# A change to a kernel

A Trainium2 kernel in raw Bass. Each change is traced through the code before it is run; then its result is given, and at the end why.

## The inputs

From the reference program:

~~~python
kernel_name = 'mk_decoder_postln_d2_seqx_r2_49fa31'
~~~

The reference program's inputs, by name, type and shape:

~~~text
x: float32 [2, 2048, 512]
ctx_1024: float32 [2, 77, 512]
L0_attn_A: float32 [512, 16, 16]
L0_attn_Bp: float32 [512, 16]
L0_attn_Cp: float32 [512, 16]
L0_attn_Dp: float32 [512]
L0_attn_Wg: float32 [512, 512]
L0_attn_bg: float32 [512]
L0_attn_gamma: float32 [512]
L0_attn_beta: float32 [512]
L0_xattn_Wk: float32 [512, 512]
L0_xattn_Wv: float32 [512, 512]
L0_xattn_bv: float32 [512]
L0_xattn_Wq: float32 [512, 512]
L0_xattn_bq: float32 [512]
L0_xattn_Wo: float32 [512, 512]
L0_xattn_bo: float32 [512]
L0_ffn_w_gate: float32 [1536, 512]
L0_ffn_w_up: float32 [1536, 512]
L0_ffn_w_down: float32 [512, 1536]
L1_attn_in_proj_w: float32 [2048, 512]
L1_attn_conv_w: float32 [1024, 1, 4]
L1_attn_conv_b: float32 [1024]
L1_attn_x_proj_w: float32 [33, 1024]
L1_attn_dt_proj_w: float32 [1024, 1]
L1_attn_dt_proj_b: float32 [1024]
L1_attn_A_log: float32 [16]
L1_attn_D: float32 [1024]
L1_attn_out_proj_w: float32 [512, 1024]
L1_attn_ln_g: float32 [1024]
L1_attn_ln_b: float32 [1024]
L1_xattn_Wq: float32 [512, 512]
L1_xattn_bq: float32 [512]
L1_xattn_Wk: float32 [512, 512]
L1_xattn_bk: float32 [512]
L1_xattn_Wv: float32 [512, 512]
L1_xattn_bv: float32 [512]
L1_xattn_Wo: float32 [512, 512]
L1_xattn_bo: float32 [512]
L1_ffn_rhs: float32 [512, 512]
~~~

## The kernel

This version passes the check below. Parts that the changes do not touch are left out, as marked.

~~~python
from contextlib import ExitStack
import numpy as np
import concourse.bass as bass
from concourse import mybir
ALU = mybir.AluOpType
ACT = mybir.ActivationFunctionType
AX = mybir.AxisListType
F32 = mybir.dt.float32
BF16 = mybir.dt.bfloat16
B, L, D = 2, 2048, 512
T = B * L
P = 128
# ... lines 13 to 54 left out
    NS = 4
# ... lines 56 to 437 left out
def ssm_stage(nc, xgp, keep, hp_d, mask, ygp):
# ... lines 439 to 441 left out
    with ExitStack() as ctx:
# ... lines 443 to 482 left out
        def _(pool):
# ... lines 484 to 498 left out
            def outputs(i):
                for u in range(2):
                    pool.wait_ge(ymm[u], 1 + i)
                    expand(nc.gpsimd, ob[:, u], keep["ck"][:, groups(i, u)], msk[:]).then_inc(obx[u], 1)
            inputs(0)
            for i in range(NP):
                for l in range(LV):
                    level(i, l)
                    if l == 3:
                        outputs(i)
# ... lines 509 to 1229 left out
NS = 16
# ... lines 1231 to 1504 left out
            def dts(m, cs):
                for c in cs:
                    i = m * CB + c
                    dve.wait_ge(ln, 1 + i + 1)
                    dve.wait_ge(pt1, 1 + i + 1)
                    nc.vector.tensor_tensor(lb[:, i % LB], lb[:, i % LB], V[:, m % 2, c], ALU.add).then_inc(ds, 1)
                for c in cs:
                    i = m * CB + c
                    dve.wait_ge(ds, 1 + i + 1)
                    nc.vector.tensor_scalar(Wm[:, m % 2, c], lb[:, i % LB], 1e-4, 10.0, ALU.max, ALU.min).then_inc(dtk, 1)
            def gather_bounds():
                dve.wait_ge(xr_, 1 + 2 * NB)
                dve.wait_ge(umd, 1 + 2 * NB)
                dve.wait_ge(bq, 2)
                nc.vector.tensor_reduce(q3[0:1, 0:1], xmx[0:1], AX.X, ALU.max).then_inc(bq, 1)
                nc.vector.tensor_scalar(xmn[:], xmn[:], -1.0, None, ALU.mult).then_inc(bv, 1)
                dve.wait_ge(bv, 2)
                nc.vector.tensor_reduce(q3[0:1, 1:2], xmn[0:1], AX.X, ALU.max).then_inc(bq, 1)
                nc.vector.tensor_tensor(xmx[:], xmx[:], xmn[:], ALU.max).then_inc(bv, 1)
                nc.vector.tensor_reduce(um[:], mxu[:].rearrange("p n c -> p c n"), AX.X, ALU.max).then_inc(bv, 1)
                dve.wait_ge(bv, 4)
                nc.vector.tensor_scalar(xmx[:], xmx[:], isb[:, 0:1], None, ALU.mult).then_inc(ak, 1)
                dve.wait_ge(ak, 3)
                nc.vector.tensor_reduce(q3[0:NX, 2:3], xmx[:], AX.X, ALU.max).then_inc(bq, 1)
            def bounds():
                dve.wait_ge(br, 4)
                nc.vector.tensor_scalar(vb[:, 0], wd[:], r3[:, 0:1], None, ALU.mult).then_inc(ak, 1)
                nc.vector.tensor_scalar(vb[:, 1], wd[:], r3[:, 1:2], -1.0, ALU.mult, ALU.mult).then_inc(ak, 1)
                dve.wait_ge(ak, 5)
                nc.vector.tensor_tensor(vb[:, 0], vb[:, 0], vb[:, 1], ALU.max).then_inc(ak, 1)
                dve.wait_ge(ak, 6)
                nc.vector.tensor_tensor(vb[:, 0], vb[:, 0], bd[:], ALU.add).then_inc(bv, 1)
                nc.vector.tensor_scalar(slow[:], slow[:], -1.0, 1e-30, ALU.mult, ALU.max).then_inc(nok, 1)
                dve.wait_ge(nok, 6)
                nc.vector.reciprocal(slow[:], slow[:]).then_inc(nok, 1)
                dve.wait_ge(nok, 7)
                dve.wait_ge(bl, 3)
                nc.vector.tensor_scalar(eb[:], vb[:, 1], 1.00001, 1e-4, ALU.mult, ALU.max).then_inc(ak, 1)
                dve.wait_ge(ak, 7)
                nc.vector.tensor_scalar(eb[:], eb[:], 10.0, None, ALU.min).then_inc(ak, 1)
                dve.wait_ge(ak, 8)
                nc.vector.scalar_tensor_tensor(out=hb_[:, 0], in0=eb[:], scalar=slow[:, 0:1], in1=um[:], op0=ALU.add, op1=ALU.mult).then_inc(ak, 1)
                nc.vector.tensor_tensor(hb_[:, 1], eb[:], um[:], ALU.mult).then_inc(ak, 1)
                dve.wait_ge(ak, 10)
                nc.vector.tensor_reduce(viol[:, 0:2], hb_[:], AX.X, ALU.max).then_inc(ak, 1)
                dve.wait_ge(ak, 11)
                nc.vector.tensor_scalar(viol[:, 0:1], viol[:, 0:1], r3[:, 2:3], 99.9, ALU.mult, ALU.is_gt).then_inc(ak, 1)
                nc.vector.tensor_scalar(viol[:, 1:2], viol[:, 1:2], r3[:, 2:3], 9.99, ALU.mult, ALU.is_gt).then_inc(ak, 1)
                nc.vector.tensor_scalar(viol[:, 2:3], fast[:], -1.999, None, ALU.is_lt).then_inc(ak, 1)
                dve.wait_ge(ak, 14)
            for n in range(NB):
                m, l = n - 1, n - 2
                if n == NB // B:
                    dve.wait_ge(cv, 1 + n * CB)
                    nc.vector.memset(xi[:, n % 2, :, 0:3], 0.0).then_inc(hz, 1)
                    dve.wait_ge(hz, 2)
                for c in range(CB):
                    conv(n, c)
                    if l >= 0 and c in (0, 1, 2):
                        dts(l, ((0, 1), (4, 5), (6, 7))[c])
                        if c == 0:
                            dts(l, (2, 3))
                    if m >= 0 and c in (3, 4):
                        largest_u(m, c - 3)
                    if m >= 0 and c == 5:
                        extremes(m)
            for c in range(0, CB, 2):
                dts(NB - 2, (c, c + 1))
            largest_u(NB - 1, 0)
            largest_u(NB - 1, 1)
            extremes(NB - 1)
            gather_bounds()
            for c in range(CB):
                dts(NB - 1, (c,))
            bounds()
I32 = mybir.dt.int32
EXP_LOW = 2.0611536224385579e-09
TC = 1024
def scan_stage(nc, keepA, viol, ident, win_t, dt_d, w_d, xd_d, xt_d, y_d, z_d):
    NCH = T // TC
# ... lines 1585 to 1590 stand in the diff
        idn = s.sb("idn", [P, P])
        Bm, Cm = s.sb("Bm", [P, NS, TC]), s.sb("Cm", [P, NS, TC])
        dt, w = s.sb("dt", [P, 2, TC]), s.sb("w", [P, 2, TC])
        X = s.sb("X", [P, RX, TC])
        Z = s.sb("Z", [P, RZ, TC])
        H = s.sb("H", [P, TC])
        xz, wz, zo = s.sb("xz", [P, KD, TB]), s.sb("wz", [P, KD, P]), s.sb("zo", [P, TB])
        yo = s.sb("yo", [P, TC])
        hc = s.sb("hc", [P, CU])
        tmp = s.sb("tmp", [P, 1])
        fl, fa, fi = s.sb("fl", [P, 1]), s.sb("fa", [P, 1]), s.sb("fi", [P, 1], I32)
        A = s.ps("A", [P, 2, TC])
        yp = s.ps("yp", [P, TC])
        zp = s.ps("zp", [P, 2, TB])
        cst, f1, f2, f3, ex, db, sn, cd, yev, yst, zm, zev, zst, seen = [
            s.sem(n) for n in ("cst", "f1", "f2", "f3", "ex", "db", "sn", "cd", "yev", "yst", "zm", "zev", "zst", "seen")]
        cp, mm, hcs = s.sem("cp", free=2), s.sem("mm", free=RZ), s.sem("hcs", free=8)
        bc = [s.sem(f"bc{n}") for n in range(NS)]
        din = [s.sem(f"din{n}") for n in range(2)]
        xin, wzi = [[s.sem(f"{n}{q}") for q in range(KD)] for n in ("xin", "wzi")]
        s.start()
        block = ctx.enter_context(nc.Block())
        def place(k):
# ... lines 1614 to 1622 stand in the diff
        UZ = 8
        NT = NU_ // UZ
        @block.sync
        def _(sp):
            sp.dma_start(idn[:], ident).then_inc(cst, 16)
            def load_dt_w(j):
                i, c = divmod(j, CB)
                cols = slice(i * TC, (i + 1) * TC)
                sp.dma_start(dt[:, j % 2], dt_d[c * P:(c + 1) * P, cols]).then_inc(din[j % 2], 16)
                sp.dma_start(w[:, j % 2], w_d[c * P:(c + 1) * P, cols]).then_inc(din[j % 2], 16)
            def load_b_c(i, n):
                cols = slice(i * TC, (i + 1) * TC)
                sp.dma_start(Bm[:, n], xd_d[1 + n:2 + n, cols].partition_broadcast(P)).then_inc(bc[n], 16)
                sp.dma_start(Cm[:, n], xd_d[1 + NS + n:2 + NS + n, cols].partition_broadcast(P)).then_inc(bc[n], 16)
            def load_xz(t, q):
                sp.dma_start(xz[:, q], xt_d[q * P:(q + 1) * P, t // CB * TB:(t // CB + 1) * TB]).then_inc(xin[q], 16)
            def load_wz(t, q):
                c = t % CB
                sp.dma_start(wz[:, q], win_t[q * P:(q + 1) * P, DI + c * P:DI + (c + 1) * P]).then_inc(wzi[q], 16)
            load_dt_w(0)
            for n in range(NS):
                load_b_c(0, n)
                if n % 4 == 3:
                    load_xz(0, n // 4)
                    load_wz(0, n // 4)
            load_dt_w(1)
            for k in range(NU_):
                i, c, n = place(k)
                j, t, q = k // NS, k // UZ, k // 2 % KD
                if n == 0 and j and j + 1 < NCH * CB:
                    sp.wait_ge(ex, 1 + j * NS)
                    sp.wait_ge(db, 1 + j * NS)
                    load_dt_w(j + 1)
                if c == CB - 1 and i + 1 < NCH:
                    if on_pool(n):
                        sp.wait_ge(cp, 3 + pooled(k) + 1)
                    else:
                        sp.wait_ge(cd, 1 + k - pooled(k) + 1)
                    load_b_c(i + 1, n)
                if k % 2 and t + 1 < NT:
                    sp.wait_ge(zm, 1 + t * KD + q + 1)
                    load_wz(t + 1, q)
                    if (t + 1) % CB == 0:
                        load_xz(t + 1, q)
                if k % UZ == 4 and t:
                    sp.wait_ge(zev, 1 + t)
                    sp.dma_start(z_d[(t - 1) % CB * P:((t - 1) % CB + 1) * P, (t - 1) // CB * TB:((t - 1) // CB + 1) * TB], zo[:]).then_inc(zst, 16)
            sp.wait_ge(zev, 1 + NT)
            sp.dma_start(z_d[(CB - 1) * P:CB * P, (T // TB - 1) * TB:T], zo[:]).then_inc(zst, 16)
            sp.wait_ge(zst, 1 + NT * 16)
        @block.gpsimd
        def _(pool):
            pool.wait_ge(f1, 2)
            nc.gpsimd.partition_all_reduce(fa[:], fl[:], P, bass.bass_isa.ReduceOp.max).then_inc(f2, 1)
            def products(k):
                i, c, n = place(k)
                j = k // NS
                pool.wait_ge(bc[n], 1 + (i + 1) * 32)
                pool.wait_ge(din[j % 2], 1 + (j // 2 + 1) * 32)
                if k >= RX:
                    pool.wait_ge(sn, 1 + k - RX + 1)
                nc.gpsimd.tensor_tensor(X[:, k % RX], Bm[:, n], w[:, j % 2], ALU.mult).then_inc(db, 1)
            def outputs(k):
                _, _, n = place(k)
                pool.wait_ge(sn, 1 + k + 1)
                pool.wait_ge(mm, 1 + k + 1)
                nc.gpsimd.tensor_tensor(Z[:, k % RZ], H[:], Cm[:, n], ALU.mult).then_inc(cp, 1)
            for k in range(NU_):
# ... lines 1691 to 1697 stand in the diff
                _, _, n = place(k)
                j = k // NS
                act.wait_ge(din[j % 2], 1 + (j // 2 + 1) * 32)
                if k > 1 and not on_pool((k - 2) % NS):
                    act.wait_ge(hcs, 9 + carried(k - 2))
                nc.scalar.activation(A[:, k % 2], dt[:, j % 2], ACT.Exp, scale=keepA[:, n:n + 1]).then_inc(ex, 1)
            def carry(k):
                i, _, n = place(k)
                if on_pool(n):
                    act.wait_ge(sn, 1 + k + 1)
                    last = H[:, TC - 1:TC]
                else:
                    act.wait_ge(cd, 1 + k - pooled(k) + 1)
                    last = A[:, k % 2, TC - 1:TC]
                if i % CPB == 0:
                    nc.scalar.copy(hc[:, k % CU:k % CU + 1], last).then_inc(hcs, 1)
            def store(j):
                i, c = divmod(j, CB)
                act.wait_ge(mm, 1 + RZ + (j + 1) * NS)
                act.wait_ge(yst, 1 + j * 16)
                nc.scalar.copy(yo[:], yp[:]).then_inc(yev, 1)
                act.wait_ge(yev, 1 + j + 1)
                act.dma_start(y_d[c * P:(c + 1) * P, i * TC:(i + 1) * TC], yo[:]).then_inc(yst, 16)
            def keep_z(t):
                act.wait_ge(zm, 1 + (t + 1) * KD)
                act.wait_ge(zst, 1 + t * 16)
                nc.scalar.copy(zo[:], zp[:, t % 2]).then_inc(zev, 1)
            decay(0)
            decay(1)
            for k in range(NU_):
                carry(k)
                if k + 2 < NU_:
                    decay(k + 2)
                if k >= NS and k % NS == 1:
                    store(k // NS - 1)
                if k >= UZ and k % UZ == 3:
                    keep_z(k // UZ - 1)
            store(NU_ // NS - 1)
            keep_z(NT - 1)
            act.wait_ge(yst, 1 + NU_ // NS * 16)
        @block.tensor
        def _(pe):
            pe.wait_ge(cst, 17)
            for k in range(NU_):
                _, _, n = place(k)
                j = k // NS
                if on_pool(n):
                    pe.wait_ge(cp, 3 + pooled(k) + 1)
                else:
                    pe.wait_ge(cd, 1 + k - pooled(k) + 1)
                if n == 0:
                    pe.wait_ge(yev, 1 + j)
                for e in range(TC // TB):
                    last = nc.tensor.matmul(yp[:, e * TB:(e + 1) * TB], idn[:], Z[:, k % RZ, e * TB:(e + 1) * TB], start=(n == 0), stop=(n == NS - 1))
                last.then_inc(mm, 1)
                if k % 2:
                    t, q = k // UZ, k // 2 % KD
                    pe.wait_ge(xin[q], 1 + (t // CB + 1) * 16)
                    pe.wait_ge(wzi[q], 1 + (t + 1) * 16)
                    if q == 0:
                        pe.wait_ge(zev, 1 + max(t - 1, 0))
                    nc.tensor.matmul(zp[:, t % 2], wz[:, q], xz[:, q], start=(q == 0), stop=(q == KD - 1)).then_inc(zm, 1)
        @block.vector
        def _(dve):
            nc.vector.tensor_reduce(fl[:], viol[:], AX.X, ALU.max).then_inc(f1, 1)
            dve.wait_ge(f2, 2)
            nc.vector.tensor_copy(fi[:], fa[:]).then_inc(f3, 1)
            dve.wait_ge(f3, 2)
            nc.vector.sem_inc(seen)
            flag = dve.value_load(fi[0:1, 0:1], min_val=0, max_val=1)
            with dve.If(flag == 0):
                for k in range(NU_):
                    i, _, n = place(k)
                    a, h = A[:, k % 2], H[:]
                    first = i % CPB == 0
                    dve.wait_ge(ex, 1 + k + 1)
# ... lines 1774 to 1780 stand in the diff
                    if not on_pool(n):
                        dve.wait_ge(sn, 1 + k + 1)
                        dve.wait_ge(mm, 1 + k + 1)
                        dve.wait_ge(bc[n], 1 + (i + 1) * 32)
                        nc.vector.tensor_tensor(Z[:, k % RZ], a, Cm[:, n], ALU.mult).then_inc(cd, 1)
            with dve.If(flag == 1):
                with dve.Fori(0, B) as b:
                    for r in range(CPB):
                        with dve.Fori(0, CB) as c:
                            for n in range(NS):
                                j = (b * CPB + r) * CB + c
                                k = j * NS + n
                                a, x = A[:, n % 2], X[:, n % RX]
                                h = H[:] if on_pool(n) else a
# ... lines 1795 to 1801 stand in the diff
                                    dve.wait_ge(hcs, 9 + b * CU + CU)
                                nc.vector.sem_inc(seen)
                                nc.vector.tensor_scalar(a, a, EXP_LOW, None, ALU.max)
                                nc.vector.tensor_scalar(x, x, 10.0, -10.0, ALU.min, ALU.max)
                                dve.drain()
                                if r == 0:
                                    nc.vector.tensor_scalar(h[:, 0:1], x[:, 0:1], 100.0, -100.0, ALU.min, ALU.max)
                                else:
                                    nc.vector.scalar_tensor_tensor(out=tmp[:], in0=a[:, 0:1], scalar=hc[:, bass.ds(c * NS + n, 1)], in1=x[:, 0:1], op0=ALU.mult, op1=ALU.add)
                                    dve.drain()
                                    nc.vector.tensor_scalar(h[:, 0:1], tmp[:], 100.0, -100.0, ALU.min, ALU.max)
                                with dve.Fori(1, TC) as t:
                                    dve.drain()
                                    nc.vector.scalar_tensor_tensor(out=tmp[:], in0=a[:, bass.ds(t, 1)], scalar=h[:, bass.ds(t - 1, 1)], in1=x[:, bass.ds(t, 1)], op0=ALU.mult, op1=ALU.add)
                                    dve.drain()
                                    nc.vector.tensor_scalar(h[:, bass.ds(t, 1)], tmp[:], 100.0, -100.0, ALU.min, ALU.max)
                                dve.drain().then_inc(sn, 1)
                                if not on_pool(n):
                                    dve.wait_ge(sn, 1 + k + 1)
                                    dve.wait_ge(mm, 1 + k + 1)
                                    dve.wait_ge(bc[n], 1 + (b * CPB + r) * 32 + 32)
                                    nc.vector.sem_inc(seen)
                                    nc.vector.tensor_tensor(Z[:, n % RZ], a, Cm[:, n], ALU.mult).then_inc(cd, 1)
def outer_stage(nc, ln_g, ln_b, skip, wout_t, y_d, u_d, z_d, x3_d, x4_d):
    with ExitStack() as ctx:
        s = Scope(nc, ctx, "ou")
        mean = s.sb("mean", [P, P])
        gc, bc, dc = s.sb("gc", [P, CB]), s.sb("bc", [P, CB]), s.sb("dc", [P, CB])
        wo = s.sb("wo", [P, CB, D])
        eps = s.sb("eps", [P, 1])
        y, z = s.sb("y", [P, 2, CB, TB]), s.sb("z", [P, 2, CB, TB])
        sq, u = s.sb("sq", [P, CB, TB]), s.sb("u", [P, CB, TB])
        rt = s.sb("rt", [P, 2, TB])
        x, o = s.sb("x", [P, NU, D]), s.sb("o", [P, NU, D])
        pm = s.ps("pm", [P, 2, TB])
        po = s.ps("po", [P, NU, D])
        nn = Norms(s, "nn")
        names = ("cst", "yin0", "yin1", "uin", "zin", "xin", "mm", "ctr", "sqd", "vm", "sd", "rs", "nr", "gb", "du", "gz", "om", "res", "ook",
                 "st", "seen", "zs")
        q = {n: s.sem(n) for n in names}
        s.start()
        block = ctx.enter_context(nc.Block())
        NB = T // TB
        yv, uv, zv = [d.rearrange("(c p) t -> p c t", p=P) for d in (y_d, u_d, z_d)]
        xr = x3_d.rearrange("(n a p) d -> n p a d", a=NU, p=P)
        xo = x4_d.rearrange("(n a p) d -> n p a d", a=NU, p=P)
        def blocks(eng, front, pair, back):
            front(0, 0)
            with eng.Fori(0, NB // 2 - 1) as j:
                pair(j * 2 + 1, j * 2, 1, True)
                pair(j * 2 + 2, j * 2 + 1, 0, True)
            pair(NB - 1, NB - 2, 1, False)
            back(NB - 1, 1)
        @block.sync
        def _(sp):
            for t, v in ((gc, ln_g), (bc, ln_b), (dc, skip), (wo, wout_t.rearrange("(k p) e -> p k e", p=P))):
                sp.dma_start(t[:], v).then_inc(q["cst"], 16)
            def load_y(n, v, gated):
                sp.wait_ge(q["gz"], 1 + gated * CB)
                sp.sem_inc(q["seen"])
                sp.dma_start(y[:, v], yv[:, :, bass.ds(n * TB, TB)]).then_inc(q[f"yin{v}"], 16)
            def load_u(n):
                sp.wait_ge(q["du"], 1 + n * CB)
                sp.sem_inc(q["seen"])
                sp.dma_start(u[:], uv[:, :, bass.ds(n * TB, TB)]).then_inc(q["uin"], 16)
            def load_z(n, v, projected):
                sp.wait_ge(q["om"], 1 + projected * NU)
                sp.wait_ge(q["zin"], 1 + n * 16)
                sp.sem_inc(q["seen"])
                sp.dma_start(z[:, v], zv[:, :, bass.ds(n * TB, TB)]).then_inc(q["zin"], 16)
            def load_x(m):
                sp.wait_ge(q["ook"], 1 + m * NU)
                sp.sem_inc(q["seen"])
                sp.dma_start(x[:], xr[bass.ds(m, 1)].rearrange("n p a d -> (n p) a d")).then_inc(q["xin"], 16)
            def store(m):
                sp.wait_ge(q["ook"], 1 + m * NU + NU)
                sp.sem_inc(q["seen"])
                sp.dma_start(xo[bass.ds(m, 1)].rearrange("n p a d -> (n p) a d"), o[:]).then_inc(q["st"], 16)
            def front(n, v):
                load_y(0, 0, 0)
# ... lines 1882 to 2432 left out
~~~

## The check

Each version is built for the chip and then run in the instruction-level simulator with its race detector on. The run must end, and the outputs must be finite and agree with the reference within bounds. A version can fail by a data race, a semaphore race, a deadlock, NaN or inf, wrong values, a read of memory that it has not written, or a refusal by the build. The simulator fills memory that was never written with NaN and refuses most reads of bytes that still belong to an earlier tile.

## Change 1, to the kernel above

~~~diff
--- before.py
+++ after.py
@@ -1585,6 +1585,7 @@
     CPB = NCH // B
     NU_ = NCH * CB * NS
     CU = CB * NS
+    PN = NS // 3
     RX, RZ = 4, 4
     with ExitStack() as ctx:
         s = Scope(nc, ctx, "sc")
@@ -1614,9 +1615,11 @@
             i, c, n = k // CU, k // NS % CB, k % NS
             return i, c, n
         def on_pool(n):
-            return n % 4 == 3
+            return n % 3 == 2 and n < NS - 1
         def pooled(k):
-            return k // 4
+            return k // NS * PN + (k % NS + 1) // 3
+        def pooled_last(k):
+            return k - 3 if k % NS > 2 else k - 4
         def carried(k):
             i, _, _ = place(k)
             return i // CPB * CU + (k % CU + 1 if i % CPB == 0 else CU)
@@ -1691,7 +1694,7 @@
                 products(k)
                 if k >= 2 and on_pool((k - 2) % NS):
                     outputs(k - 2)
-            outputs(NU_ - 1)
+            outputs(NU_ - 2)
         @block.scalar
         def _(act):
             def decay(k):
@@ -1774,7 +1777,7 @@
                     dve.wait_ge(db, 1 + k + 1)
                     if on_pool(n):
                         dve.wait_ge(cp, 3 + pooled(k))
-                        dve.wait_ge(hcs, 9 + (carried(k - 4) if k >= 4 else 0))
+                        dve.wait_ge(hcs, 9 + (carried(pooled_last(k)) if k >= 4 else 0))
                     if not first:
                         dve.wait_ge(hcs, 9 + i // CPB * CU + k % CU + 1)
                     nc.vector.tensor_tensor_scan(h if on_pool(n) else a, a, X[:, k % RX], 0.0 if first else hc[:, k % CU:k % CU + 1], ALU.mult, ALU.add).then_inc(sn, 1)
@@ -1795,7 +1798,7 @@
                                 dve.wait_ge(ex, 1 + k + 1)
                                 dve.wait_ge(db, 1 + k + 1)
                                 if on_pool(n):
-                                    dve.wait_ge(cp, 3 + j * 4 + n // 4)
+                                    dve.wait_ge(cp, 3 + j * PN + n // 3)
                                 if r == 0:
                                     dve.wait_ge(hcs, 2 + b * CU + c * NS + n)
                                 else:
~~~

### Trace

1. The hunks in order.
 - Hunk 1 adds `PN = NS // 3`, which is 5 for `NS = 16`.
 - Hunk 2 changes `on_pool` to `n % 3 == 2 and n < NS - 1` and `pooled` to `k // NS * PN + (k % NS + 1) // 3`, and adds `pooled_last`. These steer the waits on `cp` and `cd`, the choice of `H` or `A`, and who writes `Z`.
 - Hunk 3 changes the last pool call to `outputs(NU_ - 2)`.
 - Hunk 4 changes the `hcs` wait before a pooled scan to `carried(pooled_last(k))`.
 - Hunk 5 changes the slow path's `cp` wait to `3 + j * PN + n // 3`.
 - No buffer changes shape.

2. Which states go to the pool? `n % 3 == 2` below 15 gives n = 2, 5, 8, 11, 14, which is five per group of 16, so `PN = 5` agrees. No two neighbours are pooled across a group edge either: 14 is followed by 15, 16, 17 and then 18 (n = 2). The gap is 3 inside a group and 4 across an edge.

3. Starting values of the semaphores. `s.sem("cp", free=2)` lies in a class that is not printed, but the passing waits fix its value. Before the change the first pooled scan, k = 3, waits `cp >= 3 + 0` ahead of any output, so `cp` begins at 3 or more. The tensor queue waits `cp >= 3 + 0 + 1` for the first pool product, which is only a guard if `cp` begins at 3. Likewise `mm` begins at 5 (`free=RZ`; `store` waits `1 + RZ + (j + 1) * NS`), `hcs` at 9, and `sn` and `cd` at 1.

4. What must `pooled(k)` count? In the passing code `k // 4` at k = 3 is 0 and at k = 7 is 1: the pooled trips strictly before k. The new formula by n:
 - n = 0: 0; n = 1: 0; n = 2: 3 // 3 = 1; n = 3: 1; n = 4: 1; n = 5: 2; n = 8: 3; n = 11: 4; n = 14: 5; n = 15: 5.
 - For states off the pool (0, 1, 3, 4, 6, 7, 9, 10, 12, 13, 15) this equals the strict count.
 - For pooled states it includes the trip itself: 1 where 0 stood before n = 2, and 5 where 4 stood before n = 14.

5. `cd` waits use `pooled` only where `on_pool(n)` is false. At k = 0: `1 + 0 - 0 + 1` = 2, which is the first `cd` increment. At k = 3: `1 + 3 - 1 + 1` = 4, met by the products 0, 1 and 3. At k = 15: `1 + 15 - 5 + 1` = 12, eleven products. This count closes.

6. Does the inclusive value matter on the vector queue? In the `flag == 0` branch a pooled trip runs `dve.wait_ge(cp, 3 + pooled(k))` before the scan into `H`. Run by hand:
 - k = 0: scan into `A`, `sn` becomes 2; `Z[0]` is written, `cd` 2.
 - k = 1: `sn` 3, `cd` 3.
 - k = 2: `on_pool(2)` holds; the wait is `cp >= 3 + 1` = 4. `cp` is still 3.
 The only increment of `cp` printed is in `outputs`: `nc.gpsimd.tensor_tensor(Z[:, k % RZ], H[:], Cm[:, n], ALU.mult).then_inc(cp, 1)`.

7. Can the pool raise `cp` to 4 first? Its first output is `outputs(2)`, called on trip 4 after `products(4)`. It waits `pool.wait_ge(sn, 1 + k + 1)` = 4. `sn` is 3 after the scans of k = 0 and 1, and the third increment comes from the scan of k = 2, which stands behind the `cp` wait. `products(4)` itself waits `sn >= 1 + 4 - 4 + 1` = 2, which is met, so the pool does arrive at `outputs(2)` and stops there. Vector waits for pool, and pool waits for vector. The Trainium skill lists an unsatisfiable set of semaphore waits among the usual reasons for a hang. The cycle closes on every schedule of this branch.

8. Could the other branch be taken and escape? With `flag == 1` the wait is `3 + j * PN + n // 3`: n = 2 gives 3, n = 5 gives 4, n = 14 gives 7 in the first group. That is the strict count, so the vector queue passes k = 2. The tensor queue still uses `pe.wait_ge(cp, 3 + pooled(k) + 1)`.
 - k = 2: needs `cp >= 5`, so also the output of k = 5. That output needs `mm >= 7`, matmuls 0 and 1 only, so it passes late.
 - k = 14: needs `cp >= 9`, six outputs, the sixth being k = 18. `outputs(18)` waits `mm >= 1 + 18 + 1` = 20, which is 5 plus fifteen matmuls, k = 0 to 14. Matmul 14 is the one waiting.
 So this branch hangs too, at the first group's end. Both values of the flag lead to a stop.

9. The remaining places.
 - `outputs(NU_ - 2)`: the last pooled trip has n = 14, that is `NU_ - 2`. The loop's last trip covers `NU_ - 3`, n = 13, which is not pooled. No output is missed or doubled.
 - `pooled_last`: n = 5 gives k - 3 (n = 2); n = 2 of a later group gives k - 4 (n = 14). k = 2 takes 0 through `k >= 4`. Correct.
 - The sync queue's `sp.wait_ge(cp, 3 + pooled(k) + 1)` is one too high as well, which is late rather than unsafe; it lies behind the stop above.
 - Operands, engines and sizes are as before: pool products read `H` and `Cm` in SBUF, so no PSUM operand reaches GpSimd.
 - Early reads: `H` is read by the pool and scalar queues only after `sn`, and by the vector queue (slow path) only behind its own drain, and `hc` only after `hcs`, so nothing unwritten is met before the stop.

10. Weighing. The excess count makes waits too strong, so no race precedes it. The fast path stops at k = 2 with `cp` at 3 against a wait of 4 and `sn` at 3 against a wait of 4, and the slow path stops at k = 14. Both follow from printed lines and depend on no timing. The forecast is a hang.

Verdict before the run: it deadlocks (chance of passing: 2 in 100).

### Result

The version deadlocked.

~~~text
DeadlockException: Deadlock detected!
simulate(): machine quiescent with 24 timeline(s) still parked — deadlock:
  Core 0: PL waits for DVE, DVE waits for PL.
  The program has branches, so an instruction said to be still to come may never run.
  Core 0: PL is stuck at I-18627 (EventSemaphore, just before kernel.py:1692): sc_sn (Sem106) is 3 and must be >= 4. DVE I-26071 (TensorScalarPtr, kernel.py:1783) would add 1, but comes 1 instruction after I-26070, where DVE is stuck; 541 more instructions would add to it.
  Core 0: DVE is stuck at I-26070 (EventSemaphore, just before kernel.py:1783): sc_cp (Sem114) is 3 and must be >= 4. PL I-18628 (TensorTensor, kernel.py:1692) would add 1, but comes 1 instruction after I-1862
~~~

## Trying a fix

Steps 6 and 7 found it: PL holds at `sc_sn` 3 against 4 in `outputs(2)`, DVE at `sc_cp` 3 against 4 before scan 2. `pooled` must count only earlier pooled trips; mending its definition also corrects the tensor and sync waits.

~~~diff
--- before.py
+++ after.py
@@ -1618,5 +1618,5 @@
             return n % 3 == 2 and n < NS - 1
         def pooled(k):
-            return k // NS * PN + (k % NS + 1) // 3
+            return k // NS * PN + k % NS // 3
         def pooled_last(k):
             return k - 3 if k % NS > 2 else k - 4
~~~

The group terms become 0, 1, 2, 3, 4 at n = 2, 5, 8, 11, 14 and 5 at n = 15, matching the slow path. Values off the pool stay the same, so `cd` counts hold. Scan 2 then waits `cp >= 3`, and matmul 2 waits 4. Waits become weaker, so a hidden race is the risk, yet each still covers the previous use of `H`, and `mm` guards `Z`. Passing looks likely. Chance of passing: 93 in 100.

The patched version passed the check.

The pass confirms the count for the fast path: each pooled trip waits only for earlier pool products, and the tensor and sync waits that call `pooled` pass with it. It is no evidence for the slow path: the message of the unpatched run shows the vector queue inside the `flag == 0` branch, and the patch changes nothing that sets the flag. The patch cures the fault and gives up no part of the change. `pooled_last` and `outputs(NU_ - 2)` were not tested alone.

## Why change 1 failed

The deciding rule is in the code: a wait must not need an increment that itself depends on the instruction that the wait holds. Before the change `k // 4` kept to it, because with `n % 4 == 3` the quotient steps up only on the trip after a pooled one. A chip would hang too, since each engine stops at its own wait; the Trainium skill's hang page names an unsatisfiable set of semaphore waits as a cause.

The trace in hindsight. Steps 4, 6 and 7 hold and decide the case. The result also settles step 3's inferred start of `cp`, since `Scope` is left out: it is 3. Step 8's slow-path stop at k = 14 recounts correctly (`cp` at 9 needs the output of k = 18, which needs `mm` at 20, fifteen matmuls), but no run shown reached it. The patched version lacks it: the tensor wait at k = 14 becomes `3 + 4 + 1` = 8, met by the outputs of n = 2, 5, 8, 11 and 14.

To carry over. When a change to which loop trips run on which engine rewrites a closed-form counter used in semaphore waits, tabulate it at the first and last trip of each kind. Check there that it counts what each wait that uses it expects (here all earlier pooled trips and no other). A count that is too high can make a wait need an increment that depends on the instruction behind that wait, and one that is too low can leave an earlier use unguarded.
